# A change to a kernel

A Trainium2 kernel in raw Bass. Each change is traced through the code before it is run; then its result is given, and at the end why.

## The inputs

From the reference program:

~~~python
kernel_name = 'mk_decoder_postln_d1_seqx_r4_689a29'
~~~

The reference program's inputs, by name, type and shape:

~~~text
x: float32 [8, 256, 512]
fside_S2_0: float32 [256]
ctx_2048: float32 [8, 256, 512]
L0_attn_q1_w: float32 [512, 512]
L0_attn_k1_w: float32 [512, 512]
L0_attn_q2_w: float32 [512, 512]
L0_attn_k2_w: float32 [512, 512]
L0_attn_v_w: float32 [512, 512]
L0_attn_o_w: float32 [512, 512]
L0_attn_lambda_param: float32 [16]
L0_xattn_k: float32 [32, 512]
L0_ffn_w1: float32 [1365, 512]
L0_ffn_w3: float32 [1365, 512]
L0_ffn_w2: float32 [512, 1365]
~~~

## The kernel

This version passes the check below. Parts that the changes do not touch are left out, as marked.

~~~python
from contextlib import ExitStack
import numpy as np
import concourse.bass as bass
from concourse import mybir
F32 = mybir.dt.float32
F16 = mybir.dt.float16
I32 = mybir.dt.int32
ALU = mybir.AluOpType
ACT = mybir.ActivationFunctionType
AX = mybir.AxisListType.X
RMAX = bass.bass_isa.ReduceOp.max
RADD = bass.bass_isa.ReduceOp.add
ds = bass.ds
P = 128
B, S, D = 8, 256, 512
# ... lines 16 to 30 left out
CX, CQ1, CK1, CK, CLAM, CX1, CQ2, CK2, CV, CO = range(10)
W_COL = (CQ1, CK1, CQ2, CK2, CV, CO)
NMAX = 10
def wait(eng, sem, value):
    if not (isinstance(value, int) and value <= 0):
        eng.wait_ge(sem, value)
def wait_alone(eng, sem, value, passed):
    if not (isinstance(value, int) and value <= 0):
        eng.wait_ge(sem, value)
        if not isinstance(value, int):
            eng.sem_inc(passed, 1)
class Chain:
    def __init__(self, eng, sem, base=0, passed=None):
        self.eng, self.sem, self.base, self.passed, self.n = eng, sem, base, passed, 0
    def then(self, ins):
        self.n += 1
        ins.then_inc(self.sem, 1)
        wait_alone(self.eng, self.sem, self.base + self.n, self.passed)
RSQRT_STEPS = 1 + 1 + 3 * 4
def rsqrt(chain, eng, out, var, tmp, which=slice(None)):
    safe, square = (x[:, which] for x in tmp)
    chain.then(eng.tensor_scalar(safe, var, EPS, None, ALU.add))
    chain.then(eng.tensor_scalar(out.bitcast(I32), safe.bitcast(I32), -0.5, RSQRT_SEED, ALU.mult, ALU.add))
    for _ in range(3):
        chain.then(eng.tensor_tensor(square, out, out, ALU.mult))
        chain.then(eng.tensor_tensor(square, square, safe, ALU.mult))
        chain.then(eng.tensor_scalar(square, square, -0.5, 1.5, ALU.mult, ALU.add))
        chain.then(eng.tensor_tensor(out, out, square, ALU.mult))
ROOT_STEPS = 2 + 3 * 2
ROOT_SEED = RSQRT_SEED - float(2 ** 22 + 2 ** 30)
def root_column(chain, eng, out, var, tmp):
    neg_half, ratio = tmp
    chain.then(eng.tensor_scalar(neg_half, var, EPS, -0.5, ALU.add, ALU.mult))
    chain.then(eng.tensor_scalar(out.bitcast(I32), neg_half.bitcast(I32), -0.5, ROOT_SEED, ALU.mult, ALU.add))
    for _ in range(3):
        chain.then(eng.tensor_scalar(ratio, out, out, neg_half, ALU.mult, ALU.mult))
        chain.then(eng.tensor_scalar(out, ratio, 1.5, out, ALU.add, ALU.mult))
X_PART = KC * S // 2
def x_part(k):
    return slice(k * X_PART, (k + 1) * X_PART)
QK_PARTS = 4 * NBLK
def part_count(i, blk):
    return i // 2 * 2 * NBLK + 2 * blk + i % 2 + 1
def part_of(whole, blk):
    return whole.rearrange("p (c n) -> p c n", c=KC)[:, :, blk * P:(blk + 1) * P]
def weight_hi(act, t, w, staged, i):
    act.activation(w, staged, ACT.Copy, scale=t["scale"][:, W_COL[i]:W_COL[i] + 1]).then_inc(t["w_hi_ready"], 1)
def weight_lo(dve, t, w_lo, w_hi, staged, i, at):
    dve.wait_ge(t["w_hi_ready"], at)
    dve.scalar_tensor_tensor(out=w_lo, in0=staged, scalar=t["scale"][:, W_COL[i]:W_COL[i] + 1],
                             in1=w_hi, op0=ALU.mult, op1=ALU.subtract).then_inc(t["w_lo_ready"], 1)
INV_LAG, SPREAD_LAG, MIX_LAG, TR_LAG, PV_LAG, O_LAG, O_HI_LAG, O_LO_LAG = 1, 2, 2, 4, 4, 5, 5, 5
# ... lines 83 to 96 stand in the diff
PIECES = 3 * HC
PIECE_SLOTS = 3
CHUNK = WCOLS // B
TOEP_FILTERS = 8
TOEP_PARTS = 2 * FILTERS // TOEP_FILTERS
TOEP_SLOTS = 3
TOEP_AT = {(1, 1): 0, (2, 1): 1, (3, 1): 2, (3, 3): 3, (4, 1): 4, (5, 1): 5, (5, 3): 6, (6, 1): 7}
PAIRS = 2 * NBLK
FIRST, FULL, LAST = (
    dict(project=p, close=c, v_own=vo, v_first=v, o=o, resid=r, stats=st, y1=y, yT=yt) for p, c, vo, v, o, r, st, y, yt in
    ((True, False, {3: 0, 5: 1}, 13, (), (), (), (), ()),
     (True, True, {1: 1}, 13, (5, 9), (6, 10), (7, 11), (13, 14), (15,)),
     (False, True, {1: 1}, None, (5, 7), (6, 8), (7, 9), (11, 12), (13, 15))))
COPIES = 3
O_BUFS = NBLK + 1
def o_at(q, blk):
    return (q * NBLK + blk) % O_BUFS
def stack_count(n):
    return 16 * COPIES * (n + 1)
STACK_HALVES = (slice(0, 3, 2), slice(0, 4, 3), slice(1, 3))
PHASES = (slice(CX, CK1 + 1), slice(CK, CK2 + 1), slice(CV, CO + 1))
def gate_source(d, h):
    return bass.AP(tensor=d["ctx_gate"].tensor, offset=h * 2 * CH * B // 2 * D, ap=[[B // 2 * D, 2 * CH], [0, CH], [1, B // 2 * D]])
LAST_PAIR = slice(24, 32)
EARLY = ((0, slice(0, 8)), (0, slice(8, 16)), (0, slice(16, 24)), (1, slice(0, 16)))
def conv_unit(pe, t, n):
    h, bp = n // (B // 2), n % (B // 2)
    for mb in range(KC):
        cols = slice(2 * (bp * KC + mb), 2 * (bp * KC + mb) + 2)
        for k, (x, half) in enumerate(((t["prod_hi"], 0), (t["prod_hi"], 1), (t["prod_lo"], 0))):
            ins = pe.matmul(t["ps_s"][:, n % 2, mb * P:D], x[:, h % 2, cols].rearrange("p g i j -> p (g i j)"),
                            t["toep"][:, h % TOEP_SLOTS, half, 0:D - mb * P],
                            start=(mb == 0 and k == 0), stop=(mb == KC - 1 and k == 2), skip_group_check=True)
    return ins
def product_part(dve, t, h, at):
    n = at.stop - at.start
    rows = t["y1T"][:].rearrange("p q (c r s) -> p (q c r) s", c=KC // 2, r=2)[:, at, h * CH:(h + 1) * CH]
    cols = t["ctx_cols"][h % 2].rearrange("p (g j) -> p g j", j=CH)[:, at]
    return dve.tensor_tensor(t["prod"][:, h % 2, at], rows.unsqueeze(3).broadcast_to([P, n, CH, CH]),
                             cols.unsqueeze(2).broadcast_to([P, n, CH, CH]), ALU.mult)
def product_hi(act, t, h, at):
    return act.copy(t["prod_hi"][:, h % 2, at], t["prod"][:, h % 2, at])
def product_lo(pool, t, h, at):
    return pool.tensor_tensor(t["prod_lo"][:, h % 2, at], t["prod"][:, h % 2, at], t["prod_hi"][:, h % 2, at], ALU.subtract)
def attention(nc, t, d):
    with ExitStack() as ctx:
        sb = lambda name, shape, dt: ctx.enter_context(nc.sbuf_tensor(name, shape, dt))
        sem = lambda name: ctx.enter_context(nc.semaphore(name))
        w_hi, w_lo, ident = 0, 1, t["ident"]
        w4 = lambda half, i: t["w"](half, i).rearrange("p (c n) -> p c n", c=KC)
        x_hi, x_lo, xT, qk, w_chunk = (t[k] for k in ("x_hi", "x_lo", "xT", "qk", "w_chunk"))
        x_stage = t["stack_room"]
# ... lines 149 to 202 left out
        ps_p = ctx.enter_context(nc.psum_tensor("ps_p", [P, 2, S], F32))
# ... lines 204 to 224 left out
        cmax_done, cmax_ready, ctx_row_done, ctx_row_ready, ctx_all_done = (
            sem("cmax_done"), sem("cmax_ready"), sem("ctx_row_done"), sem("ctx_row_ready"), sem("ctx_all_done"))
        table_loaded = sem("table_loaded")
        ctx_chain, ctx_scale_ready, ones_ready = sem("ctx_chain"), sem("ctx_scale_ready"), sem("ones_ready")
        wsum_ready, wall_done, limit_chain = sem("wsum_ready"), sem("wall_done"), sem("limit_chain")
# ... lines 230 to 244 left out
        def _(sp):
# ... lines 246 to 275 left out
                    sp.dma_start(t["first_pieces"][c], d["wpieces"][c]).then_inc(t["piece_loaded"][c], 16)
            def step(b, par, now):
                n, m = b + 1, b - 1
                if now["project"]:
                    wait_alone(sp, chunk_summed, n * 3, passed)
                    sp.dma_start(w_chunk[:], d["wffn"][:, :, ds(n * CHUNK, CHUNK)]).then_inc(chunk_loaded, 16)
                for blk in range(NBLK):
                    if (b, blk) in CTX_LOAD_AT:
                        load_ctx(CTX_LOAD_AT.index((b, blk)))
                    if now == LAST and blk == 1:
                        first_loads()
                    if blk == 2:
                        wait_alone(sp, resid_done, b * SB, passed)
                        sp.dma_start(x_rows[:].rearrange("p (o s) n -> p o s n", o=1),
                                     d["x"][ds(b, 1)].rearrange("o (s p) n -> p o s n", p=P)).then_inc(rows_loaded, 16)
                    if now["close"] and blk == 3:
                        wait_alone(sp, y1_ready, (m + 1) * SB, passed)
                        sp.dma_start(d["y1_rows"][ds(m, 1)].rearrange("o (s p) n -> p o s n", p=P),
                                     y1[:, 1 - par, :, :].rearrange("p (o s) n -> p o s n", o=1)).then_inc(y1_stored, 16)
                        wait_alone(sp, y1_stored, 16 * (m + 1), passed)
                    if now["project"]:
                        wait_alone(sp, qk_lo, n * PAIRS + 2 * blk + 2, passed)
                        wait_alone(sp, scores_done, b * H + 4 * blk + 4, passed)
                        for row, halves in enumerate(STACK_HALVES):
                            sp.dma_start(stack[HD * row:HD * row + HD, blk, :, :, :, :], qk[:, blk % 2, halves, :, :]).then_inc(stacked[blk], 16)
                    if (b, blk) in TOEP_AT:
                        toeplitz(TOEP_AT[b, blk])
            def drain():
                m = B - 1
                sp.wait_ge(y1_ready, (m + 1) * SB)
                sp.dma_start(d["y1_rows"][ds(m, 1)].rearrange("o (s p) n -> p o s n", p=P),
                             y1[:, 1, :, :].rearrange("p (o s) n -> p o s n", o=1)).then_inc(y1_stored, 16)
                sp.wait_ge(y1_stored, 16 * (m + 1))
            def load_x(n):
                if n >= 2:
                    sp.wait_ge(t["w_lo_ready"], part_count(n // 2, NBLK - 1))
                sp.dma_start(x_at(n), d["xT"][:, n * KC * S:(n + 1) * KC * S]).then_inc(x_loaded[n], 16)
            def load_weight(i):
                sp.dma_start(staged(i), d["wproj"][:, i, :]).then_inc(w_loaded[i], 16)
            def stack_copies(blk):
                sp.wait_ge(qk_lo, NBLK + blk + 1)
                for row, halves in enumerate(STACK_HALVES):
                    sp.dma_start(stack[HD * row:HD * row + HD, blk, :, :, :, :], qk_at(blk)[:, halves, :, :]).then_inc(stacked[blk], 16)
            load_x(0)
            sp.dma_start(filt, d["filt"]).then_inc(filt_loaded, 16)
            sp.dma_start(lam[:], d["lam"].rearrange("(o h) -> o h", o=1).broadcast_to([P, H])).then_inc(lam_loaded, 16)
            for i in range(4):
                load_weight(i)
            load_x(1)
            load_weight(4)
            sp.dma_start(w_chunk[:], d["wffn"][:, :, 0:CHUNK]).then_inc(chunk_loaded, 16)
            sp.wait_ge(t["w_lo_ready"], part_count(1, NBLK - 1))
# ... lines 328 to 336 stand in the diff
            stack_copies(2)
            stack_copies(3)
            steps(sp, step, drain)
        @block.tensor
        def _(pe):
            def v_product(at, s):
                for c in range(KC):
                    for k, (x, w) in enumerate(((x_hi, w_hi), (x_lo, w_hi), (x_hi, w_lo))):
                        ins = pe.matmul(ps_g[:], x[:, at, c * S + s * P:c * S + s * P + P], w4(w, 4)[:, c, :],
                                        start=(c == 0 and k == 0), stop=(c == KC - 1 and k == 2))
                ins.then_inc(v_done, 1)
            def y1_transposes(q, k):
                for c in range(2):
                    for s in range(SB):
                        ins = pe.matmul(ps_g[:, c * S + s * P:c * S + s * P + P],
                                        y1[:, q % 2, s, (2 * k + c) * P:(2 * k + c + 1) * P], ident[:],
                                        start=True, stop=True, is_transpose=True, skip_group_check=True)
                ins.then_inc(yT_done, 1)
            def step(b, par, now):
                n, m = b + 1, b - 1
                for slot in range(H):
                    blk, j = slot // PER_BLK, slot % PER_BLK
                    if j == 0:
                        pe.wait_ge(stacked[blk], stack_count(b))
                    wait(pe, exp_done, b * H + slot - 1)
                    if now == FIRST and slot == 1:
                        pe.wait_ge(qk_lo, PAIRS)
                    for w in range(2):
                        for s in range(SB):
                            ins = pe.matmul(ps_s[:, 2 * (slot % 2) + w, s, :], stack[:, blk, j, 0, w, s * P:s * P + P],
                                            stack[:, blk, j, 1, w, :], start=True, stop=True)
                    ins.then_inc(scores_done, 1)
                    if (at := lagging(b, par, slot, TR_LAG, now)) is not None:
                        q, h, _ = at
                        pe.wait_ge(mix_done, q * H + h + 1)
                        wait(pe, mixedT_ready, q * H + h)
                        for kb in range(SB):
                            for s in range(SB):
                                ins = pe.matmul(ps_t[:, kb, s * P:s * P + P], mixed[:, h % 2, s, kb * P:kb * P + P], ident[:],
                                                start=True, stop=True, is_transpose=True, skip_group_check=True)
                        ins.then_inc(tr_done, 1)
                    if now["project"] and slot % 2 == 0:
                        blk, w_at = slot // 4, slot % 4
                        if slot == 0:
                            pe.wait_ge(x_lo_ready, (n + 1) * 2)
                        if n > 1 or slot > 0:
                            pe.wait_ge(qk_lo, n * PAIRS + slot // 2)
                        for i in range(2):
                            for c in range(KC):
                                for k, (w, x) in enumerate(((w_hi, x_hi), (w_hi, x_lo), (w_lo, x_hi))):
                                    ins = pe.matmul(ps_p[:, i, :], w4(w, w_at + i)[:, c, blk * P:blk * P + P],
                                                    x[:, 1 - par, c * S:c * S + S], start=(c == 0 and k == 0), stop=(c == KC - 1 and k == 2))
# ... lines 389 to 406 left out
                        y1_transposes(m - 1, 1)
                    if slot in now["o"]:
                        s = now["o"].index(slot)
                        if s == 1:
                            pe.wait_ge(resid_done, m * SB + 1)
                        else:
                            pe.wait_ge(v_ready, (b + 1) * SB)
                            wait(pe, yT_ready, m * 2)
                            pe.wait_ge(t["w_lo_ready"], QK_PARTS + 4)
                        for c in range(KC):
                            if s == 0:
                                pe.wait_ge(o_lo_ready, m * NBLK + c + 1)
                            for k, (o, w) in enumerate(((o_hi, w_hi), (o_lo, w_hi), (o_hi, w_lo))):
                                ins = pe.matmul(ps_g[:], o[:, o_at(m, c), s * P:s * P + P], w4(w, 5)[:, c, :],
                                                start=(c == 0 and k == 0), stop=(c == KC - 1 and k == 2))
                        ins.then_inc(proj_done, 1)
                    if slot in now["yT"]:
                        k = now["yT"].index(slot)
                        pe.wait_ge(y1_ready, (m + 1) * SB)
                        if k == 1:
                            pe.wait_ge(yT_ready, m * 2 + 1)
                        elif now["project"]:
                            pe.wait_ge(v_ready, n * SB + 1)
                        else:
                            pe.wait_ge(resid_done, (m + 1) * SB)
                        y1_transposes(m, k)
                    if (at := lagging(b, par, slot, PV_LAG, now)) is not None and at[1] % PER_BLK == PER_BLK - 1:
                        q, last, qp = at
                        blk = last // PER_BLK
                        if blk == 0:
                            pe.wait_ge(v_ready, (q + 1) * SB)
                        wait(pe, o_whole_ready, q * NBLK + blk)
                        pe.wait_ge(mixedT_ready, q * H + last + 1)
                        for kb in range(SB):
                            for j in range(PER_BLK):
                                h = blk * PER_BLK + j
                                ins = pe.matmul(ps_o[HD * j:HD * j + HD, 0:S], v[:, qp, kb, h * HD:h * HD + HD], mixedT[:, h % PER_BLK, kb, :],
                                                start=(kb == 0), stop=(kb == SB - 1), skip_group_check=True)
                        pe.wait_ge(inv_spread_ready, q * NBLK + blk + 1)
                        for s in range(SB):
                            ins = pe.matmul(ps_o[:, S + s * P:S + s * P + P], inv_spread[:, s, :], ident[:],
                                            start=True, stop=True, is_transpose=True, skip_group_check=True)
                        ins.then_inc(pv_done, 1)
                    if now == FIRST and slot == X_ROW_SLOT:
                        pe.wait_ge(v_ready, SB)
                        pe.wait_ge(xmax_ready, 1)
                        pe.matmul(ps_g[0:1, 0:P], x_max[:, LATE_X:LATE_X + 1], ident[:], start=True, stop=True, is_transpose=True,
                                  skip_group_check=True).then_inc(x_row_done, 1)
                    if now == FIRST and slot == X_TAKE_SLOT:
                        pe.wait_ge(ones_ready, 1)
                        pe.wait_ge(x_put, 1)
                        pe.matmul(ps_g[:, P:P + 1], ones[0:1, :], x_row[:], start=True, stop=True, skip_group_check=True).then_inc(x_take_done, 1)
                    if now == LAST and slot == CTX_ROW_SLOT:
                        pe.wait_ge(cmax_ready, 1)
                        pe.matmul(ps_p[0:1, 1, 0:P], ctx_max[:, CTX_CHUNKS:CTX_CHUNKS + 1], ident[:], start=True, stop=True, is_transpose=True,
                                  skip_group_check=True).then_inc(ctx_row_done, 1)
                    if now == LAST and slot == CTX_TAKE_SLOT:
                        pe.wait_ge(ctx_row_ready, 1)
                        pe.matmul(ps_p[:, 1, P:P + 1], ones[0:1, :], ctx_row[:], start=True, stop=True, skip_group_check=True).then_inc(ctx_all_done, 1)
                    if now == LAST and slot == WALL_SLOT:
                        pe.wait_ge(qk_lo, B * PAIRS)
                        pe.wait_ge(ones_ready, 1)
                        pe.wait_ge(wsum_ready, 1)
                        pe.matmul(ps_p[:, 0, 0:3], ones[:], wsum[:], start=True, stop=True, skip_group_check=True).then_inc(wall_done, 1)
            def drain():
                m, last = B - 1, (B - 1) * H
                bank = lambda k: ps_s[:, k]
                def transposes(h, out):
                    pe.wait_ge(mix_done, last + h + 1)
                    for kb in range(SB):
                        for s in range(SB):
                            ins = pe.matmul(out[:, kb, s * P:s * P + P], mixed[:, h % 2, s, kb * P:kb * P + P], ident[:],
                                            start=True, stop=True, is_transpose=True, skip_group_check=True)
                    ins.then_inc(tr_done, 1)
                def project(s, c):
                    out = bank(1).rearrange("p a n -> p (a n)") if s == 0 else ps_g[:]
                    for k, (o, w) in enumerate(((o_hi, w_hi), (o_lo, w_hi), (o_hi, w_lo))):
                        ins = pe.matmul(out, o[:, o_at(m, c), s * P:s * P + P], w4(w, 5)[:, c, :], start=(c == 0 and k == 0), stop=(c == KC - 1 and k == 2))
                    if c == KC - 1:
                        ins.then_inc(proj_done, 1)
                pe.wait_ge(mixedT_ready, last + 12)
                transposes(12, ps_t)
                pe.wait_ge(limit_chain, 1)
                pe.wait_ge(ctx_chain, 1)
                transposes(13, ps_p)
                pe.wait_ge(exp_done, last + 15)
                transposes(14, bank(0))
                pe.wait_ge(yT_ready, m * 2)
                for c in range(2):
                    pe.wait_ge(o_lo_ready, m * NBLK + c + 1)
                    for s in range(SB):
                        project(s, c)
                pe.wait_ge(exp_done, last + 16)
                transposes(15, bank(2))
                pe.wait_ge(mixedT_ready, last + 13)
                pe.wait_ge(inv_spread_ready, B * NBLK)
                for s in range(SB):
                    ins = pe.matmul(ps_t[:, 0, s * P:s * P + P], inv_spread[:, s, :], ident[:], start=True, stop=True, is_transpose=True,
                                    skip_group_check=True)
                ins.then_inc(spread_done, 1)
                pe.wait_ge(o_whole_ready, B * NBLK - 1)
                pe.wait_ge(mixedT_ready, last + 16)
                for kb in range(SB):
                    for j in range(PER_BLK):
                        h = H - PER_BLK + j
                        ins = pe.matmul(ps_o[HD * j:HD * j + HD, 0:S], v[:, 1, kb, h * HD:h * HD + HD], mixedT[:, j, kb, :],
                                        start=(kb == 0), stop=(kb == SB - 1), skip_group_check=True)
                ins.then_inc(pv_done, 1)
# ... lines 515 to 547 left out
        def _(act):
# ... lines 549 to 555 left out
            def split_x(n, par, k):
                act.wait_ge(x_loaded[n], 16)
                wait(act, v_done, (n - 1) * SB)
                if n >= 2:
                    act.wait_ge(x_scales_ready, 1)
                act.activation(x_hi[:, par, x_part(k)], x_at(n)[:, x_part(k)], ACT.Copy, scale=scale_of_x(n)).then_inc(x_hi_ready, 1)
# ... lines 562 to 566 left out
            def step(b, par, now):
# ... lines 568 to 572 left out
                for slot in range(H):
# ... lines 574 to 611 left out
                        y1T_copy(m, k)
                    if slot == YT_LATE and m >= 1:
                        y1T_copy(m - 1, 1)
                    if now == LAST and slot == COLS_SLOT:
                        act.wait_ge(ctx_scale_ready, 1)
                        for h in range(2):
                            act.wait_ge(t["cols_loaded"][h], 16)
                            act.activation(t["ctx_cols"][h], t["ctx_cols"][h], ACT.Copy, scale=t["ctx_scal"][:, 0:1]).then_inc(t["cols_scaled"], 1)
                    if now["project"] and slot in SUM_SLOTS:
                        k = SUM_SLOTS.index(slot)
                        act.wait_ge(chunk_loaded, (n + 1) * 16)
                        act.activation(w_chunk[:, k, :], w_chunk[:, k, :], ACT.Abs, accum_out=t["w_sums"][:, n, k:k + 1]).then_inc(chunk_summed, 1)
                    if now == FIRST and slot in FIRST_X_HI_SLOTS:
                        split_x(n + 1, par, FIRST_X_HI_SLOTS.index(slot))
            def drain():
                m, last = B - 1, (B - 1) * H
                def copy_mixed(h, src):
                    act.wait_ge(tr_done, last + h + 1)
                    act.copy(mixedT[:, h % PER_BLK, :, :], src).then_inc(mixedT_ready, 1)
                def o_high(blk):
                    act.wait_ge(o_whole_ready, m * NBLK + blk + 1)
                    act.copy(o_hi[:, o_at(m, blk), :], o_whole[:]).then_inc(o_hi_ready, 1)
                copy_mixed(12, ps_t[:])
                copy_mixed(13, ps_p[:])
                for k in range(2):
                    act.wait_ge(t["early_prod"], k + 1)
                    product_hi(act, t, *EARLY[k]).then_inc(t["early_hi"], 1)
                o_high(2)
                copy_mixed(14, ps_s[:, 0])
                copy_mixed(15, ps_s[:, 2])
                act.wait_ge(spread_done, 1)
                act.copy(inv_rows[:], ps_t[:, 0, :]).then_inc(inv_rows_ready, 1)
                o_high(3)
                for k in range(2, 4):
                    act.wait_ge(t["early_prod"], k + 1)
                    product_hi(act, t, *EARLY[k]).then_inc(t["early_hi"], 1)
                for k in range(2):
                    act.wait_ge(yT_done, m * 2 + k + 1)
                    pair = t["y1T"][:, m - 1:m + 1, :].rearrange("p q (c r s) -> p (q c) r s", c=KC // 2, r=2)
                    act.copy(pair[:, 2 * k:2 * k + 2, 1, :], ps_s[:, 2 + k]).then_inc(yT_ready, 1)
            def pair_hi(p):
                w, blk = p // NBLK, p % NBLK
                act.wait_ge(qk_done, p + 1)
                act.copy(qk_at(blk)[:, 0:4:2, w, :], ps_s[:, p % 4]).then_inc(qk_hi, 1)
            def qk_weights(w, blk):
                for i in (2 * w, 2 * w + 1):
                    weight_hi(act, t, part_of(t["w"](0, i), blk), part_of(staged(i), blk), i)
            act.wait_ge(ones_ready, 1)
            act.copy(wsum[:, 0:1], ones[:, 0:1]).then_inc(table_loaded, 1)
            act.wait_ge(scaled, 1)
            for k in range(2):
# ... lines 663 to 687 stand in the diff
            score_scales = [load_scales(0), load_scales(1)]
            steps(act, step, drain)
            act.wait_ge(yT_ready, 2 * B)
        @block.gpsimd
        def _(pool):
            def ratio_of(q, h):
                pool.wait_ge(exp_done, q * H + h + 1)
                pool.tensor_scalar(share[:, h % 4], sums[:, h % 4, 0], t["neg_lam"][:, h:h + 1], None, ALU.mult).then_inc(share_ready, 1)
                pool.wait_ge(share_ready, q * H + h + 1)
                pool.wait_ge(inv_done, q * H + h + 1)
                pool.tensor_tensor(ratio[:, h % 4], share[:, h % 4], inv[:, h % (2 * PER_BLK), 1], ALU.mult).then_inc(ratio_ready, 1)
            def step(b, par, now):
                m = b - 1
                for slot in range(H):
                    if (at := lagging(b, par, slot, INV_LAG, now)) is not None:
                        ratio_of(at[0], at[1])
                    if (at := lagging(b, par, slot, SPREAD_LAG, now)) is not None and at[1] % PER_BLK == PER_BLK - 1:
                        q, h, _ = at
                        blk = h // PER_BLK
                        wait_alone(pool, inv_done, q * H + h + 1, passed)
                        wait_alone(pool, pv_done, q * NBLK + blk, passed)
                        heads = slice(blk % 2 * PER_BLK, blk % 2 * PER_BLK + PER_BLK)
                        pool.tensor_copy(inv_spread[:].rearrange("p s (j d) -> p s j d", j=PER_BLK),
                                         inv[:, heads, 0, :].rearrange("p j s -> p s j").unsqueeze(3).broadcast_to([P, SB, PER_BLK, HD]))\
                            .then_inc(inv_spread_ready, 1)
                    if (at := lagging(b, par, slot, O_LO_LAG, now)) is not None and at[1] % PER_BLK == PER_BLK - 1:
                        q, h, _ = at
                        blk = h // PER_BLK
                        pool.wait_ge(o_whole_ready, q * NBLK + blk + 1)
                        pool.tensor_copy(o_hi[:, o_at(q, blk), :], o_whole[:]).then_inc(o_hi_ready, 1)
                        pool.wait_ge(o_hi_ready, q * NBLK + blk + 1)
                        pool.tensor_tensor(o_lo[:, o_at(q, blk), :], o_whole[:], o_hi[:, o_at(q, blk), :], ALU.subtract).then_inc(o_lo_ready, 1)
                    if now["close"] and slot == now["stats"][-1]:
                        wait_alone(pool, moments_done, (m + 1) * SB, passed)
                        rsqrt(Chain(pool, rstd_chain, m * RSQRT_STEPS, passed), pool, rstd[:], moments[:, :, 1], nt)
                    if b >= 1 and b + 2 < B and slot in X_HI_SLOTS:
                        k, n = X_HI_SLOTS.index(slot), b + 2
                        pool.wait_ge(x_loaded[n], 16)
                        pool.wait_ge(v_done, (n - 1) * SB)
                        pool.wait_ge(x_scales_ready, 1)
                        pool.tensor_scalar(x_hi[:, par, x_part(k)], x_at(n)[:, x_part(k)], scale_of_x(n), None, ALU.mult).then_inc(x_hi_ready, 1)
            def drain():
                ratio_of(B - 1, H - 1)
                pool.wait_ge(inv_done, B * H)
                pool.wait_ge(pv_done, B * NBLK - 1)
                heads = slice(PER_BLK, 2 * PER_BLK)
                pool.tensor_copy(inv_spread[:].rearrange("p s (j d) -> p s j d", j=PER_BLK),
                                 inv[:, heads, 0, :].rearrange("p j s -> p s j").unsqueeze(3).broadcast_to([P, SB, PER_BLK, HD]))\
                    .then_inc(inv_spread_ready, 1)
                for k in range(4):
                    pool.wait_ge(t["early_hi"], k + 1)
# ... lines 739 to 749 left out
        def _(dve):
# ... lines 751 to 784 left out
            def weight_limits():
                mean, scal = t["w_mean"], t["ffn_scal"]
                dve.wait_ge(wall_done, 1)
                ch = Chain(dve, limit_chain)
# ... lines 789 to 797 left out
            def split_x(n, par, k):
                dve.wait_ge(x_hi_ready, n * 2 + k + 1)
                wait(dve, v_done, (n - 1) * SB)
                dve.scalar_tensor_tensor(out=x_lo[:, par, x_part(k)], in0=x_at(n)[:, x_part(k)], scalar=scale_of_x(n),
                                         in1=x_hi[:, par, x_part(k)], op0=ALU.mult, op1=ALU.subtract).then_inc(x_lo_ready, 1)
            def step(b, par, now):
                n, m = b + 1, b - 1
                for slot in range(H):
# ... lines 806 to 864 left out
                    x_slots = FIRST_X_LO_SLOTS if now == FIRST else X_LO_SLOTS
                    if n + 1 < B and slot in x_slots:
                        split_x(n + 1, par, x_slots.index(slot))
                    if now == FIRST and slot in X_MAX_SLOTS:
                        for k in range(LATE_X):
                            if X_MAX_SLOTS[k] == slot:
                                x_maximum(2 + k)
                    if now == FIRST and slot == X_MAX_SLOTS[-1]:
                        dve.wait_ge(xmax_done, LATE_X)
                        dve.tensor_reduce(x_max[:, LATE_X:LATE_X + 1], x_max[:, 0:LATE_X], AX, ALU.max).then_inc(xmax_ready, 1)
                    if now == FIRST and slot == X_PUT_SLOT:
                        x_put_rows()
                    if now == FIRST and slot == X_SCALE_SLOT:
# ... lines 878 to 881 left out
                    if now == FIRST and slot == 0:
                        pair_lo(PAIRS - 1)
# ... lines 884 to 888 left out
                    if (b, slot) in CTX_MAX_AT:
                        ctx_maximum(CTX_MAX_AT.index((b, slot)))
                    if now == LAST and slot == CTX_SUM_SLOT:
                        dve.wait_ge(cmax_done, CTX_CHUNKS)
                        dve.tensor_reduce(ctx_max[:, CTX_CHUNKS:CTX_CHUNKS + 1], ctx_max[:, 0:CTX_CHUNKS], AX, ALU.max).then_inc(cmax_ready, 1)
                    if now == LAST and slot == CTX_PUT_SLOT:
                        dve.wait_ge(ctx_row_done, 1)
                        dve.tensor_reduce(ctx_row[:], ps_p[0:1, 1, 0:P], AX, ALU.max).then_inc(ctx_row_ready, 1)
                    if now == LAST and slot == CTX_SCALE_SLOT:
# ... lines 898 to 965 left out
                    ch.then(dve.tensor_scalar(t["scale"][:, CK:CK + 1], t["scale"][:, CK:CK + 1], 8192.0, None, ALU.mult))
                    ch.then(dve.tensor_scalar(t["scale"][:, CLAM:CLAM + 1], t["scale"][:, CLAM:CLAM + 1], 0.5, None, ALU.mult))
                    at = slice(CX1, CK2 + 1)
                ch.then(dve.tensor_scalar(t["scale"][:, at], t["scale"][:, at], 4.0, None, ALU.mult))
                dve.nop().then_inc(scaled, 1)
            def pair_lo(p):
                w, blk = p // NBLK, p % NBLK
                dve.wait_ge(qk_hi, p + 1)
                dve.tensor_tensor(qk_at(blk)[:, 1:4:2, w, :], ps_s[:, p % 4], qk_at(blk)[:, 0:4:2, w, :], ALU.subtract).then_inc(qk_lo, 1)
            def qk_weights(w, blk):
                for i in (2 * w, 2 * w + 1):
                    weight_lo(dve, t, part_of(t["w"](1, i), blk), part_of(t["w"](0, i), blk), part_of(staged(i), blk), i, part_count(i, blk))
            def score_unscale():
                un = t["unscale"]
                ch.then(dve.reciprocal(un[:, CX:CK2 + 1], t["scale"][:, CX:CK2 + 1]))
                ch.then(dve.tensor_tensor(prep_tmp[:, 2:3], un[:, CQ1:CQ1 + 1], un[:, CK1:CK1 + 1], ALU.mult))
                ch.then(dve.tensor_tensor(prep_tmp[:, 3:4], un[:, CQ2:CQ2 + 1], un[:, CK2:CK2 + 1], ALU.mult))
                ch.then(dve.tensor_scalar(scale_base[:, 0:2], prep_tmp[:, 2:4], float(HD) ** -0.5, None, ALU.mult))
                for n, c in enumerate((CX, CX1)):
                    ch.then(dve.tensor_scalar(t["score_scale"][:, 2 * n:2 * n + 2], scale_base[:, 0:2], un[:, c:c + 1], un[:, c:c + 1], ALU.mult, ALU.mult))
                ch.then(dve.tensor_scalar(t["neg_lam"][:], lam[:], -1.0, None, ALU.mult))
                ch.then(dve.tensor_scalar(t["neg_score_scale"][:, 0:4], t["score_scale"][:, 0:4], -1.0, None, ALU.mult))
                dve.nop().then_inc(unscaled, 1)
            def attention_unscale():
                un = t["unscale"]
                ch.then(dve.reciprocal(un[:, CV:CO + 1], t["scale"][:, CV:CO + 1]))
                ch.then(dve.tensor_tensor(prep_tmp[:, 2:3], un[:, CV:CV + 1], un[:, CO:CO + 1], ALU.mult))
                ch.then(dve.tensor_tensor(scale_base[:, 2:3], un[:, CLAM:CLAM + 1], prep_tmp[:, 2:3], ALU.mult))
                for n, c in enumerate((CX, CX1)):
                    ch.then(dve.tensor_tensor(t["attn_unscale"][:, n:n + 1], scale_base[:, 2:3], un[:, c:c + 1], ALU.mult))
            def x_first_maximum(n, c):
                dve.wait_ge(x_loaded[n], 16)
                ch.then(dve.tensor_reduce(part_max[:, c:c + 1], x_at(n), AX, ALU.max, apply_absolute_value=True))
            ch.then(dve.memset(part_max[:], 0.0))
            x_first_maximum(0, CX)
            dve.wait_ge(filt_loaded, 16)
            ch.then(dve.tensor_reduce(part_max[0:FILTERS, CK:CK + 1], filt, AX, ALU.max, apply_absolute_value=True))
            dve.wait_ge(lam_loaded, 16)
            ch.then(dve.tensor_reduce(part_max[:, CLAM:CLAM + 1], lam[:], AX, ALU.max, apply_absolute_value=True))
            ch.then(dve.tensor_scalar(part_max[:, CLAM:CLAM + 1], part_max[:, CLAM:CLAM + 1], 1.0, None, ALU.add))
            weight_max(0)
            weight_max(1)
            dve.nop().then_inc(max_ready, 1)
            weight_max(2)
            scale_of(0)
            for k in range(2):
                split_x(0, 0, k)
            qk_weights(0, 0)
            qk_weights(0, 1)
            weight_max(3)
            x_first_maximum(1, CX1)
# ... lines 1017 to 1043 stand in the diff
PAIRS_B = B // 2
UNITS = FILTERS * PAIRS_B
TOKENS = 2 * CH
ROWS = FILTERS // 2
TILE_UNITS = 4 * PAIRS_B
TILES = FILTERS // 4
GATED = 6
Y2_BUFS = 3
HID_AT, HID_SLOTS, LATE, DOWN_LAG = 7, 13, 5, 2
TERNARY_LAG = 1
PIECE_AT = (4, 7, 10, 13, 16, 19, 22, 25)
W_AT, U_AT, U_COPY_AT, Z_AT, Y1S_AT = (2, 10), (4, 12), (4, 12), (6, 14), (7, 15)
RESID_AT, Y2_AT, Y2T_AT, Y2_HI_AT, Y2_LO_AT = (10, 2), (12, 4), (13, 5), (13, 5), (14, 6)
SUM_AT, RESID3_AT, OUT_AT, COLS_AT = 1, 5, 9, 3
def convolution_feed_forward(nc, t, d):
    with ExitStack() as ctx:
        sb = lambda name, shape, dt: ctx.enter_context(nc.sbuf_tensor(name, shape, dt))
        sem = lambda name: ctx.enter_context(nc.semaphore(name))
        ident, ternary, inv_mean, scal, toep, ctx_cols, first_pieces = (
            t[k] for k in ("ident", "ternary", "inv_mean", "ffn_scal", "toep", "ctx_cols", "first_pieces"))
        gate_rows = [rows.rearrange("p (b n) -> p b n", n=D) for rows in t["gate_rows"]]
        toep_loaded, cols_loaded, cols_scaled, gate_rows_loaded, piece_loaded = (
            t[k] for k in ("toep_loaded", "cols_loaded", "cols_scaled", "gate_rows_loaded", "piece_loaded"))
        prod, prod_hi, prod_lo, conv_done = (t[k] for k in ("prod", "prod_hi", "prod_lo", "conv_done"))
        gated = sb("gated", [P, GATED, D], F32)
        pick = sb("pick", [P, 2, 4 * CH], F32)
        same = sb("same", [P, P // CH], F32)
        skip = sb("skip", [P, ROWS], F32)
        skip_mix = sb("skip_mix", [P, P], F32)
        y1_rows = sb("y1_tok", [P, 2, D], F32)
        ctx_rows = sb("ctx_tok", [P, 2, D], F32)
        gate_in = sb("gate_in", [P, D], F32)
        spread = sb("spread", [P, D], F32)
        stats = sb("stats2", [P, 2, 2, 6], F32)
        moments = sb("moments2", [P, 2, 2, 2], F32)
        rstd = sb("rstd2", [P, 2, 2], F32)
        nt = [sb(f"newton2_{k}", [P, 2, 2], F32) for k in range(2)]
        y2 = sb("y2", [P, Y2_BUFS, 2, D], F32)
        y2_hi = sb("y2_hi", [P, 2, KC, 2 * P], F16)
        y2_lo = sb("y2_lo", [P, 2, KC, 2 * P], F16)
        h1 = sb("h1", [P, 2, S], F32)
        g = sb("g", [P, 2, S], F32)
        g_hi = sb("g_hi", [P, 4, S], F16)
        g_lo = sb("g_lo", [P, 4, S], F16)
        late_pieces = sb("late_pieces", [P, PIECE_SLOTS - 1, 3 * D], F32)
        rounded = sb("rounded", [P, 2, D], F32)
        pieces = lambda c: first_pieces[c] if c < PIECE_SLOTS else late_pieces[:, c % PIECE_SLOTS - 1, :] if c % PIECE_SLOTS else first_pieces[0]
        ps_c, ps_r, ps_f = t["ps_s"][:, 0:2], t["ps_s"][:, 2], t["ps_s"][:, 3]
        ps_h = ctx.enter_context(nc.psum_tensor("ps_h", [P, 2, 2, S], F32))
        ps_y = ctx.enter_context(nc.psum_tensor("ps_y", [P, 2, D], F32))
        rows_loaded = [sem(f"token_rows_loaded{k}") for k in range(2)]
        skip_loaded, stored = sem("skip_loaded"), [sem(f"stored{k}") for k in range(2)]
# ... lines 1096 to 1559 left out
~~~

## The check

Each version is built for the chip and then run in the instruction-level simulator with its race detector on. The run must end, and the outputs must be finite and agree with the reference within bounds. A version can fail by a data race, a semaphore race, a deadlock, NaN or inf, wrong values, a read of memory that it has not written, or a refusal by the build. The simulator fills memory that was never written with NaN and refuses most reads of bytes that still belong to an earlier tile.

## Change 1, to the kernel above

~~~diff
--- before.py
+++ after.py
@@ -83,14 +83,14 @@
 YT_LATE = 3
 SUM_SLOTS = (7, 10, 14)
 X_HI_SLOTS, X_LO_SLOTS = (5, 9), (8, 12)
-FIRST_X_HI_SLOTS, FIRST_X_LO_SLOTS = (11, 12), (13, 15)
+FIRST_X_HI_SLOTS, FIRST_X_LO_SLOTS = (12, 13), (14, 15)
 LATE_X = B - 2
-X_MAX_SLOTS, X_ROW_SLOT, X_PUT_SLOT, X_TAKE_SLOT, X_SCALE_SLOT = (3, 4, 5, 6, 7, 7), 8, 9, 9, 10
+X_MAX_SLOTS, X_ROW_SLOT, X_PUT_SLOT, X_TAKE_SLOT, X_SCALE_SLOT = (3, 4, 5, 6, 7, 7), 8, 9, 10, 11
 CTX_CHUNKS = 8
-CTX_MAX_AT = ((1, 2), (2, 2), (3, 2), (4, 2), (5, 2), (6, 2), (7, 1), (7, 3))
-CTX_LOAD_AT = ((0, 3), (1, 1), (2, 1), (3, 1), (4, 1), (5, 1), (6, 1), (6, 3))
+CTX_MAX_AT = ((1, 2), (2, 2), (3, 2), (4, 2), (5, 2), (5, 4), (6, 2), (6, 4))
+CTX_LOAD_AT = ((0, 3), (1, 1), (2, 1), (3, 1), (4, 1), (4, 3), (5, 1), (5, 3))
 COLS_SLOT = 10
-CTX_SUM_SLOT, CTX_ROW_SLOT, CTX_PUT_SLOT, CTX_TAKE_SLOT, CTX_SCALE_SLOT = 4, 5, 6, 6, 7
+CTX_SUM_SLOT, CTX_ROW_SLOT, CTX_PUT_SLOT, CTX_TAKE_SLOT, CTX_SCALE_SLOT = 0, 3, 4, 6, 7
 V_LO_SLOTS, UNSCALE_SLOT = (1, 2), 4
 OUT_HI_SLOTS, OUT_LO_AT = (6, 8), ((0, 14), (1, 2))
 WSUM_SLOT, WALL_SLOT, LIMIT_SLOT = 0, 1, 2
@@ -328,9 +328,9 @@
             load_weight(5)
             load_x(2)
             load_x(3)
+            stack_copies(0)
             sp.wait_ge(filt_lo_ready, 1)
             sp.dma_start(d["filt_halves"].rearrange("a f n -> f a n"), filt_halves).then_inc(filt_stored, 16)
-            stack_copies(0)
             stack_copies(1)
             for n in range(4, B):
                 load_x(n)
@@ -663,25 +663,25 @@
                 split_x(0, 0, k)
             for blk in range(NBLK):
                 qk_weights(0, blk)
+            pair_hi(0)
+            pair_hi(1)
             act.wait_ge(scaled, 2)
+            qk_weights(1, 0)
+            pair_hi(2)
+            qk_weights(1, 1)
+            pair_hi(3)
+            qk_weights(1, 2)
+            pair_hi(4)
+            qk_weights(1, 3)
             act.activation(filt_halves[:, 0, :], filt, ACT.Copy, scale=t["scale"][0:FILTERS, CK:CK + 1]).then_inc(filt_hi_ready, 1)
-            pair_hi(0)
-            qk_weights(1, 0)
-            pair_hi(1)
-            qk_weights(1, 1)
-            qk_weights(1, 2)
-            pair_hi(2)
-            qk_weights(1, 3)
-            pair_hi(3)
+            pair_hi(5)
+            split_x(1, 1, 0)
+            split_x(1, 1, 1)
+            pair_hi(6)
+            pair_hi(7)
             act.wait_ge(chunk_loaded, 16)
             for k in range(3):
                 act.activation(w_chunk[:, k, :], w_chunk[:, k, :], ACT.Abs, accum_out=t["w_sums"][:, 0, k:k + 1]).then_inc(chunk_summed, 1)
-            pair_hi(4)
-            split_x(1, 1, 0)
-            split_x(1, 1, 1)
-            pair_hi(5)
-            pair_hi(6)
-            pair_hi(7)
             act.wait_ge(scaled, 3)
             weight_hi(act, t, t["w"](0, 4), staged(4), 4)
             act.wait_ge(unscaled, 1)
@@ -1017,27 +1017,27 @@
             dve.nop().then_inc(max_ready, 1)
             for blk in range(2, NBLK):
                 qk_weights(0, blk)
+            pair_lo(0)
+            pair_lo(1)
             scale_of(1)
+            qk_weights(1, 0)
+            pair_lo(2)
+            qk_weights(1, 1)
+            pair_lo(3)
+            pair_lo(4)
+            qk_weights(1, 2)
+            qk_weights(1, 3)
+            score_unscale()
+            pair_lo(5)
             dve.wait_ge(filt_hi_ready, 1)
             dve.scalar_tensor_tensor(out=filt_halves[:, 1, :], in0=filt, scalar=t["scale"][0:FILTERS, CK:CK + 1],
                                      in1=filt_halves[:, 0, :], op0=ALU.mult, op1=ALU.subtract).then_inc(filt_lo_ready, 1)
-            qk_weights(1, 0)
-            pair_lo(0)
-            qk_weights(1, 1)
-            pair_lo(1)
-            qk_weights(1, 2)
-            pair_lo(2)
-            qk_weights(1, 3)
-            pair_lo(3)
-            score_unscale()
-            pair_lo(4)
             weight_max(4)
             weight_max(5)
             dve.nop().then_inc(max_ready, 1)
-            pair_lo(5)
+            pair_lo(6)
             split_x(1, 1, 0)
             split_x(1, 1, 1)
-            pair_lo(6)
             scale_of(2)
             steps(dve, step, drain)
 GROUPS = KC * B
~~~

### Trace

1. Hunks in order.
 - Constants: FIRST_X_HI/LO, X_TAKE and X_SCALE slots move (ps_g, x_hi, x_lo). CTX_MAX_AT and CTX_LOAD_AT move into steps 4 to 6. CTX_SUM goes 4→0, CTX_ROW 5→3 and CTX_PUT 6→4 (ps_p, ctx_max, ctx_row).
 - SP: `stack_copies(0)` moves ahead of the `filt_lo_ready` wait.
 - ACT preamble: pair_hi, qk_weights, filt_hi, split_x(1) and the w_chunk sums are reordered (ps_s, qk, w_hi_ready, qk_hi).
 - DVE preamble: pair_lo, qk_weights, filt_lo and split_x(1) are reordered (qk_lo, w_lo_ready).

2. First-step x slots. Does split_x still follow the scales? ACT runs `act.wait_ge(x_scales_ready, 1)` for n=2, and DVE runs `dve.wait_ge(x_hi_ready, n * 2 + k + 1)`, values 5 and 6. Slots 12/13 then 14/15 stay in order. Step 1 needs `x_lo_ready` of (1+1+1)*2 = 6, which is reached at DVE slot 15 of step 0.

3. ps_g in step 0: row at PE slot 8, put at DVE 9, take at PE 10 (`x_put`), scale at DVE 11, v at PE 13. The wait that v takes is in left-out lines, so nothing is concluded about it.

4. Chunk loads and maxima: k=5 loads at (4,3) and is reduced at (5,4); k=6 at (5,1) and (6,2); k=7 at (5,3) and (6,4). Each load precedes its maximum. Could a slot-reuse wait in load_ctx deadlock? Even with one buffer, SP at (5,3) would await the maximum at (6,2), and PE's own wait for that SP copy is for block 3 of step 6, slot 12. No cycle is visible; the body of load_ctx is left out.

5. The last step, where ps_p is shared. ps_p is `[P, 2, S]` F32, 2*256*4 = 2048 bytes, exactly one bank. At slot 1 PE writes `ps_p[:, 0, 0:3]` and raises `wall_done`. At LIMIT_SLOT 2, DVE runs weight_limits: `dve.wait_ge(wall_done, 1)`, then `Chain(dve, limit_chain)`. Its reads are partly left out, but the drain's `pe.wait_ge(limit_chain, 1)` before `transposes(13, ps_p)` marks the chain's first instruction as the reader of ps_p.

6. PE's next write there is the row transpose into `ps_p[0:1, 1, 0:P]`, now at slot 3: same bank, and quadrant 0 is also covered by the all-partition wall. Its only own wait is `pe.wait_ge(cmax_ready, 1)`. Formerly cmax_ready came from DVE slot 4, after the slot-2 limits, whose chain waits for each instruction. Now it comes from slot 0, before the limits, so it proves nothing about them.

7. Does another PE wait at slot 3 order it? `exp_done` concerns head 2, on ACT. The transposes at TR_LAG 4 take head 15 of step 6: `mix_done` for that head comes at MIX_LAG 2, DVE slot 1, still before the limits. The PV branch for block 3 waits `o_whole_ready` for block 2, whose head 11 plus O_LAG 5 is slot 0; `mixedT_ready` and `inv_spread_ready` also derive from earlier heads. The o slots of LAST are 5 and 7, too late. The late y1 transpose and v product have waits in left-out lines; only a wait that implies the limits' read is finished could close this, and no printed line shows that.

8. Effect: PE may write the bank while DVE reads the wall columns. The Trainium skill's PSUM page says two engines on one bank and quadrant collide even at disjoint columns, and must be semaphore-guarded by bank. The rest of the chain is ordered: put waits `ctx_row_done`, take waits `ctx_row_ready`.

9. Preamble deadlock? DVE pair_lo(4) precedes qk_weights(1, 2), but pair 4 (w=1, blk=0) needs only parts 9 and 10 from qk_weights(1, 0), already issued. pair_hi(4) follows ACT's qk_weights(1, 2), which has no wait on DVE's low part. Pair 6 needs qk_weights(1, 2), issued before pair_lo(6). `scaled` 2 is raised by scale_of(1) after pair_lo(1), whose pair_hi(1) now precedes ACT's wait. No cycle.

10. SP: stack_copies(0) needs qk_lo 5, from pair_lo(4), ahead of filt_lo; it cannot block.

11. DVE split_x(1) now follows pair_lo(6), so qk_lo 7 releases `stack_copies(2)` before x_at(1) is read. `x_stage = t["stack_room"]` suggests x shares bytes with the stack. Before, split_x preceded pair_lo(6), which ordered it. The layout is left out, so this is a second possible race, met earlier.

12. Ranking: no build refusal or hang is visible. Step 11 would come first if the layout overlaps; steps 5 to 8 show the lost ps_p ordering more firmly. Both are unordered accesses, so a data race is forecast.

Verdict before the run: it fails with a data race (chance of passing: 13 in 100).

### Result

The version failed with a data race.

~~~text
PsumBankConflict: PSUM bank conflict (core 0): PE WRITE(ps_p) and the earlier DVE READ(ps_p) both use PSUM bank 6, partitions 0-31, and nothing orders them: the earlier instruction is DVE instruction #812 and engine PE is only synchronized with DVE instructions through #809.
Prior Instruction I-8788 : DVE TensorScalarPtr wait:S[wall_done]>=1 out=[dt.float32@w_mean_set:[[3, 128], [1, 3]]] in=[dt.float32@ps_p_set:[[512, 128], [1, 3]], 0.0000014308608342616935] op0=AluOpType.mult reverse0=False op1=AluOpType.bypass reverse1=False apply_transpose=False is_tensor_scalar_addr=False is_scalar_tensor_tensor=False is_tensor_tensor_scan=False negate_second_output=False  update:S[limit_chain]++1
Current Instruction I-4087 :  PE Matmult wait:S[cmax_ready]>=1 out=[dt.float32@ps_p_set+256:[[512, 1], [1, 128]]] in=[dt.float32@ident_set:[[128, 128], [1, 128]], dt.float32@ctx_max_set+8:[[9, 128], [1, 1]]] start_tensor_calc=True stop_tensor_calc=True is_transpose=True tile_size=(128, 32) tile_position=(0, 0)  update:S[ctx_row_done]++1
~~~

## Trying a fix

Steps 5 to 8 hold. DVE #812 is the first `limit_chain` instruction, reading the wall columns of `ps_p`, bank 6. The row transpose waits only for `cmax_ready`, now raised earlier, and PE knows DVE only through #809. It needs `limit_chain` at 1, as in the drain.

~~~diff
--- before.py
+++ after.py
@@ -458,4 +458,5 @@
                         pe.matmul(ps_g[:, P:P + 1], ones[0:1, :], x_row[:], start=True, stop=True, skip_group_check=True).then_inc(x_take_done, 1)
                     if now == LAST and slot == CTX_ROW_SLOT:
+                        pe.wait_ge(limit_chain, 1)
                         pe.wait_ge(cmax_ready, 1)
                         pe.matmul(ps_p[0:1, 1, 0:P], ctx_max[:, CTX_CHUNKS:CTX_CHUNKS + 1], ident[:], start=True, stop=True, is_transpose=True,
~~~

The increment belongs to the DVE read itself, so PE writes bank 6 only after it. Later chain increments follow the counted one. No cycle is visible: the limits at DVE slot 2 need `wall_done` from PE slot 1, before the new wait at slot 3. The put and take keep their waits. What remains is a hidden race in `stack_room`, `ps_g` or the context buffers, whose lines are partly left out; that keeps some doubt. Chance of passing: 80 in 100.

The patched version passed the check.

The run confirms that one wait for the reading instruction's own increment closes the pair, with no deadlock and no other fault that the check reports; the patched version was not run on a chip. It cures the fault and keeps every moved slot; the cost is that PE, which takes its instructions in order, holds the row transpose and the matmuls after it until that read is done. "Steps 5 to 8 hold" is too broad: step 7's `exp_done` wait concerns head 1, not "head 2".

## Why change 1 failed

The deciding rule is from the Trainium skill's PSUM page: accesses of two engines to one bank and quadrant must be kept apart, even at disjoint columns. Before the change, the sum at slot 4 followed the limits in DVE program order, and their `Chain` waited for each instruction, so `cmax_ready` implied a finished read. On a chip, an overlap raises `PSUM_COLLISION` and can spoil the limits' read; whether the timing makes them overlap is not run.

The trace in hindsight. Steps 5, 6 and 8 decided it, and the conclusion of step 7 holds. Recounted: 2048 bytes, `x_lo_ready` 6, parts 9 and 10, and `qk_lo` 5 for the first stack copy all hold.

One detail of step 7 is false: at slot 3 PE waits for `exp_done` of b*H + 2, and `ratio_of` waits for q*H + h + 1 for head h counted from 0, so that is head 1, not head 2. The conclusion does not change.

Step 7 stayed open on left-out waits for the late y1 transpose and v product; the message settles that nothing orders the pair. Steps 3 and 4 left doubts on unseen lines. Step 11 rested on a guess about the layout of `stack_room`; the patched version keeps that order of `split_x` and `pair_lo(6)` and passes, so the check finds no race there.

To carry over. When a producer moves earlier on its engine, list what its semaphore used to imply about older instructions of that engine, and check every waiter that touches a PSUM bank and quadrant those instructions still access, or that writes bytes they still use or uses bytes they still write.
